# A change to a kernel

A Trainium2 kernel in raw Bass. Each change is traced through the code before it is run; then its result is given, and at the end why.

## The inputs

From the reference program:

~~~python
kernel_name = 'mk_macaron_d1_jaxref_r8_966d9e'
~~~

The reference program's inputs, by name, type and shape:

~~~text
L0_attn_hidden_states: float32 [16, 256, 128]
L0_attn_Wq: float32 [128, 128]
L0_attn_Wk: float32 [128, 128]
L0_attn_Wv: float32 [128, 128]
L0_attn_Wb: float32 [128, 4]
L0_attn_conv_q_w: float32 [128, 4]
L0_attn_conv_k_w: float32 [128, 4]
L0_attn_conv_v_w: float32 [128, 4]
L0_attn_ms_w3: float32 [128, 3]
L0_attn_ms_w15: float32 [128, 15]
L0_attn_ms_w31: float32 [128, 31]
L0_attn_kernel_mix_w: float32 [96, 32]
L0_attn_channel_mixer_w: float32 [128, 128]
L0_attn_fusion_w1: float32 [140, 256]
L0_attn_fusion_b1: float32 [256]
L0_attn_fusion_w2: float32 [256, 12]
L0_attn_fusion_b2: float32 [12]
L0_attn_o_norm_w: float32 [32]
L0_attn_Wo: float32 [128, 128]
L0_ffn_gate_w: float32 [8, 128]
L0_ffn_wi_gate: float32 [8, 512, 128]
L0_ffn_wi_up: float32 [8, 512, 128]
L0_ffn_wo: float32 [8, 128, 512]
~~~

## The kernel

This version passes the check below. Parts that the changes do not touch are left out, as marked.

~~~python
from contextlib import ExitStack
import numpy as np
import concourse.bass as bass
from concourse import mybir
F32 = mybir.dt.float32
F32R = mybir.dt.float32r
BF16 = mybir.dt.bfloat16
U32 = mybir.dt.uint32
ALU = mybir.AluOpType
ACT = mybir.ActivationFunctionType
AX = mybir.AxisListType
P = 128
BATCH, SEQ, D = 16, 256, 128
H, DH = 4, 32
CHUNK = 32
NT = BATCH * SEQ // P
TPP = 4
NPAIR = NT // TPP
# ... lines 19 to 21 left out
E, TOPK, F = 8, 2, 512
CAP = int(BATCH * SEQ / E * 1.25)
SLOTS = E * CAP
CT = CAP // P
HALF = CAP // 2
# ... lines 27 to 34 left out
GRP = 8
YB = NT
SEQS = GRP * P // SEQ
HALVES = 2
HCH = NCH // HALVES
# ... lines 40 to 43 left out
NGRP = NT // GRP
# ... lines 45 to 50 left out
C_TRASH = C_TOKEN + NT
C_END = C_TRASH + 2 * CT
ROW = D + 1 + TOPK
WIDE = ROW + D
NX = 4
OPEN_TILES = 3
SPARE = 2 * CT * P
NTOK = BATCH * SEQ
APART = 2 * NTOK
NL = SLOTS // P
S_LANE, S_BASE, S_ROW, S_TILE = 0, P, P + NL, P + NL + 1
# ... lines 62 to 68 stand in the diff
    c[:, C_ID:C_ID + P] = np.eye(P)
    c[:, C_HEAD:C_HEAD + H] = p[:, None] // DH == np.arange(H)[None, :]
    e = np.arange(CHUNK)
    c[:, C_NEG:C_NEG + CHUNK] = -1.0 * (e[None, :] < p[:, None] % CHUNK)
    c[:, C_INC:C_INC + CHUNK] = p[:, None] % CHUNK <= e[None, :]
    c[:, C_IOTA:C_IOTA + E] = np.arange(E)
    c[:, C_TOKEN:C_TOKEN + NT] = p[:, None] + P * np.arange(NT)[None, :] - APART
    c[:, C_TRASH:C_END] = NTOK + p[:, None] + P * np.arange(2 * CT)[None, :]
    return c
def spot_constants():
# ... lines 79 to 82 left out
    c[:, S_TILE:S_END] = P * np.arange(NT)
# ... lines 84 to 87 left out
def bc(ap, shape):
    return ap.to_broadcast(list(shape))
# ... lines 90 to 92 left out
    def sb(self, name, shape, dt=F32):
        return self.ctx.enter_context(self.nc.sbuf_tensor(name, list(shape), dt))
    def ps(self, name, shape, dt=F32):
        return self.ctx.enter_context(self.nc.psum_tensor(name, list(shape), dt))
    def sem(self, name):
        return self.ctx.enter_context(self.nc.semaphore(name))
class Raw:
# ... lines 100 to 132 left out
    def folding(self, pool, k, folded):
        w31 = lambda lag: self.ms31[:, LAGS - 1 - lag:LAGS - lag]
        head = lambda h: slice(h * DH, h * DH + DH)
        wide = lambda ap: bc(ap.unsqueeze(2), [P, H, DH])
# ... lines 137 to 215 left out
    def __init__(self, eng, sem, base=0):
        self.eng, self.sem, self.base, self.n = eng, sem, base, 0
# ... lines 218 to 221 left out
def scatter(pool, k, io, j, sent):
    pool.indirect_dma_start(io.queue, bass.IndirectOffsetOnAxis(ap=k.slot[:, j, 1:2], axis=0),
                            k.xn[:, j, :], None, bounds_check=SLOTS - 1, oob_is_err=False).then_inc(sent, 16)
# ... lines 225 to 227 left out
def gather(pool, table, index, dst, got):
    pool.indirect_dma_start(dst, None, table, bass.IndirectOffsetOnAxis(ap=index, axis=0)).then_inc(got, 16)
# ... lines 230 to 234 left out
def find_spots(dve, link, place, base, lane):
    link(dve.tensor_scalar(base, place, -(P - 1) / 2.0, ROUND, ALU.add, ALU.add))
    link(dve.tensor_scalar(base, base, -ROUND, None, ALU.add))
    link(dve.tensor_tensor(lane, place, base, ALU.subtract))
def mark_spots(dve, link, k, g, base, lane, by_lane, by_base, spots, marked):
    dve.tensor_tensor(by_lane, bc(k.spots[:, S_LANE:S_LANE + P].unsqueeze(1), [P, GRP, P]),
                      bc(lane.unsqueeze(2), [P, GRP, P]), ALU.is_equal)
    link(dve.tensor_tensor(by_base, bc(k.spots[:, S_BASE:S_BASE + NL].unsqueeze(1), [P, GRP, NL]),
                           bc(base.unsqueeze(2), [P, GRP, NL]), ALU.is_equal))
    dve.tensor_scalar(spots[:, :, 0, :], by_base, k.spots[:, S_ROW:S_ROW + 1], None, ALU.mult)
    dve.tensor_tensor(spots[:, :, 1, :], by_base,
                      bc(k.spots[:, S_TILE + g * GRP:S_TILE + (g + 1) * GRP].unsqueeze(2), [P, GRP, NL]),
# ... lines 247 to 255 left out
                            bounds_check=NTOK - 1, oob_is_err=False).then_inc(stored, 16)
def route(nc, io, keep, raw):
    k = keep
    with ExitStack() as ctx:
# ... lines 260 to 270 stand in the diff
        prod, pos = sb("prod", [P, GRP * TOPK, E]), sb("pos", [P, GRP, TOPK])
        place, valid = sb("place", [P, NT, TOPK]), sb("valid", [P, NT, TOPK])
        warm = sb("warm", [P, 2 * P], BF16)
        gap, ratio, share = sb("gap", [P, NT]), sb("ratio", [P, NT]), sb("share", [P, NT, TOPK])
# ... lines 275 to 277 left out
        tri = sb("tri", [P, 2 * P])
        ptr = m.ps("r1_ptr", [P, 2, 512])
        pidle = m.ps("r1_pidle", [P, 512])
        plog = [m.ps(f"r1_plog{i}", [P, 512]) for i in range(2)]
        ppos, plist, pbase = (m.ps("r1_" + n, [P, 512]) for n in ("ppos", "plist", "pbase"))
        chain = sem("chain")
        xgot, cleared, cgot, wiped = [sem(f"xgot{i}") for i in range(NGRP)], sem("cleared"), sem("cgot"), sem("wiped")
        sgot, later = sem("sgot"), sem("later")
        summed, centred = sem("summed"), sem("centred")
        varied, rooted, factored, normed = sem("varied"), sem("rooted"), sem("factored"), sem("normed")
# ... lines 288 to 293 stand in the diff
        block = ctx.enter_context(nc.Block(no_gpsimd_drain=True))
        @block.sync
        def _(sp):
            x = io.x.rearrange("(n p) d -> p n d", p=P)
            def keep_rows(g):
                sp.wait_ge(normed, g + 1)
                sp.dma_start(table_rows(io.table, g), k.xn[:, own(g), :]).then_inc(k.tabled, 16)
            sp.dma_start(k.x[:, own(0), :], x[:, own(0), :]).then_inc(xgot[0], 16)
            sp.dma_start(k.const[:], io.const).then_inc(cgot, 16)
            sp.dma_start(k.gate[:], io.gate).then_inc(cgot, 16)
            sp.dma_start(tri[:], io.tri).then_inc(cgot, 16)
            for g in range(1, NGRP):
                sp.dma_start(k.x[:, own(g), :], x[:, own(g), :]).then_inc(xgot[g], 16)
# ... lines 307 to 319 left out
            keep_rows(2)
            keep_rows(3)
            sp.wait_ge(later, 16 * (len(loads) + 2))
        @block.vector
# ... lines 324 to 336 stand in the diff
                dve.scalar_tensor_tensor(k.gate[:], plist[:, 0:E], -1.0 / D, k.gate[:], ALU.mult, ALU.add).then_inc(centred, 1)
# ... lines 338 to 345 stand in the diff
                for j in range(GRP):
# ... lines 347 to 359 stand in the diff
                link(dve.tensor_tensor(k.count[:], k.count[:], more[:], ALU.add))
                dve.tensor_copy(seen[(g + 1) % 2][:, 0, :], k.count[:])
            def assign(g):
                dve.wait_ge(placed, g + 1)
                link(dve.tensor_tensor(prod[:], ppos[:, 0:GRP * TOPK * E].rearrange("p (a b) -> p a b", b=E),
# ... lines 365 to 371 stand in the diff
                dve.tensor_scalar(k.slot[:, own(g), :], place[:, own(g), :], float(SLOTS), None, ALU.add).then_inc(slotted, 1)
            def mark(g):
                if not g:
                    dve.wait_ge(sgot, 16)
                find_spots(dve, link, place[:, own(g), 0], base[:], lane[:])
                behind(dve, listed, g)
                mark_spots(dve, link, k, g, base[:], lane[:], by_lane[:], by_base[:], spots[:], marked)
            dve.memset(warm[:], 0.0).then_inc(warmed, 1)
            for i, eps in enumerate((LN_EPS, L2_EPS, RMS_EPS)):
                last = dve.memset(k.eps[:, i:i + 1], eps)
            last.then_inc(warmed, 1)
            dve.memset(seen[0][:], 0.0)
# ... lines 384 to 419 stand in the diff
            mark(3)
            dve.wait_ge(listed, NGRP)
            link(dve.tensor_copy(found[:], plist[:, 0:NL]))
            dve.tensor_tensor(k.inv[:], found[:], plist[:, NL:2 * NL], ALU.add).then_inc(indexed, 1)
            dve.wait_ge(based, 1)
            dve.tensor_copy(raw.base[:].rearrange("p a b -> p (a b)"), pbase[:, 0:3 * D])
            dve.wait_ge(powered, 1)
            link(dve.tensor_scalar(gap[:], ratio[:], 1.0, None, ALU.add))
            link(dve.reciprocal(share[:, :, 0], gap[:]))
            link(dve.tensor_tensor(share[:, :, 1], share[:, :, 0], ratio[:], ALU.mult))
            dve.scalar_tensor_tensor(k.share[:], share[:], 0.5, valid[:], ALU.mult, ALU.mult)
# ... lines 431 to 438 stand in the diff
                    last = act.activation(k.xn[:, j, 0:D], k.x[:, j, :], ACT.Identity, bias=offset[:, j:j + 1],
                                          scale=rstd[:, j:j + 1])
                last.then_inc(normed, 1)
            def keep(g):
                for n in range(2):
                    act.wait_ge(turned, g * 2 + n + 1)
                    act.activation(xT[:, n * 512:n * 512 + 512], ptr[:, n, :], ACT.Copy).then_inc(evac, 1)
            act.wait_ge(warmed, 2)
            act.activation(ratio[:, 0:3], k.eps[:], ACT.Sqrt)
# ... lines 448 to 461 stand in the diff
        @block.tensor
        def _(pe):
            def turn(g):
                pe.wait_ge(xgot[g], 16)
                for n in range(2):
                    behind(pe, evac, 2 * g + n - 1 if g else 0)
                    for j in range(4):
                        mm = pe.transpose(ptr[:, n, j * P:j * P + P], k.x[:, g * GRP + n * 4 + j, :],
                                          k.const[:, C_ID:C_ID + P])
                    mm.then_inc(turned, 1)
            def score(g):
                if not g:
                    pe.wait_ge(centred, 1)
                pe.wait_ge(evac, 2 * g + 2)
                behind(pe, ranked, g - 1)
# ... lines 477 to 482 stand in the diff
                pe.matmul(ppos[:, 0:GRP * TOPK * E], k.upper[:], flat, start=True, stop=False)
                for j in range(GRP - 1):
                    pe.matmul(ppos[:, (j + 1) * TOPK * E:GRP * TOPK * E], k.ones[:],
                              bc(flat[:, j:j + 1, :], [P, GRP - 1 - j, TOPK * E]), start=False, stop=False)
                pe.matmul(ppos[:, 0:GRP * TOPK * E], k.ones[:], bc(seen[g % 2][:], [P, GRP, TOPK * E]),
                          start=False, stop=True).then_inc(placed, 1)
            def list_spots(g):
                pe.wait_ge(marked, g + 1)
                for j in range(GRP):
                    at = g * GRP + j
                    mm = pe.matmul(plist[:, 0:2 * NL], by_lane[:, j, :], spots[:, j, :, :].rearrange("p t a -> p (t a)"),
                                   start=(at == 0), stop=(at == NT - 1))
# ... lines 495 to 499 left out
            pe.matmul(plist[:, 0:E], tri[:, P:2 * P], k.gate[:], start=True, stop=True).then_inc(summed, 1)
# ... lines 501 to 518 left out
            count(2)
            keep_clock(pe, k, pidle, 12)
            list_spots(2)
            count(3)
# ... lines 523 to 528 stand in the diff
        def _(pool):
            pool.memset(raw.blank[:], 0.0).then_inc(wiped, 1)
            pool.memset(raw.mixT[:], 0.0).then_inc(wiped, 1)
            pool.memset(raw.w1s[:], 0.0).then_inc(wiped, 1)
            pool.memset(raw.w1t[:], 0.0).then_inc(wiped, 1)
            pool.wait_ge(cleared, 16 * CLEARS)
            for j in range(EARLY):
# ... lines 536 to 561 left out
def experts(nc, io, keep, name, raw=None, spent=None):
    k = keep
    with ExitStack() as ctx:
        m = Memory(nc, ctx)
        sem = lambda s: m.sem(f"{name}_{s}")
        sb = lambda s, shape, dt=F32: m.sb(f"{name}_{s}", shape, dt)
# ... lines 568 to 570 left out
        token = sb("token", [P, TOPK * E, CT], U32)
        factor = None if raw else sb("factor", [P, TOPK * E, CT])
        xhi, xlo = ([sb(f"x{n}{i}", [P, CAP], F32R) for i in range(2)] for n in ("hi", "lo"))
        whi, wlo = ([sb(f"w{n}{i}", [P, 2, F], F32R) for i in range(2)] for n in ("hi", "lo"))
        sg = [sb(f"sg{i}", [P, HALF]) for i in range(2)]
        hid = [sb(f"hid{i}", [P, FT, CAP]) for i in range(2)]
# ... lines 577 to 582 left out
        xgot = [sem(f"xgot{i}") for i in range(NX)]
# ... lines 584 to 594 left out
        NQ = TOPK * E
# ... lines 596 to 598 left out
        TURN_AT = lambda q: 1 if q else 5
        REST_AT = 1
        SPLIT_AT = (3, 5)
        EVAC_AT = (3, 4, 5, 6, 7)
# ... lines 603 to 609 stand in the diff
        def rows_of(q):
            return xs[q % NX]
        def picked_in(buffer, end):
            return len([p for p in range(1, end) if p % NX == buffer])
# ... lines 614 to 639 left out
        def _(sp):
            def load_rows(q):
                c, e = divmod(q, E)
                if q == E:
                    sp.wait_ge(queued, 16 * NT)
                rows_read(sp, q - NX)
                if not c:
                    sp.dma_start(rows_of(q), io.line[e * CAP:(e + 1) * CAP, :].rearrange(
                        "(s p) d -> p s d", p=P)).then_inc(xgot[q % NX], 16)
                    return
                sp.dma_start(rows_of(q)[:, :, 0:ROW], io.queue[e * CAP:(e + 1) * CAP, :].rearrange(
                    "(s p) d -> p s d", p=P)).then_inc(xgot[q % NX], 16)
# ... lines 652 to 660 left out
            def store(q):
                c, e = divmod(q, E)
                sp.wait_ge(rready, CT * (q + 1))
                sp.dma_start(io.rows[e * CAP:(e + 1) * CAP, :].rearrange("(s p) d -> p s d", p=P),
# ... lines 665 to 669 left out
            else:
                sp.wait_ge(k.lined, 16 * NT)
# ... lines 672 to 697 left out
        def _(pe):
            def turn(q, part):
                if q >= LINED:
                    pe.wait_ge(xgot[q % NX], rows_got(q))
                elif q:
                    pe.wait_ge(picked[q % NX], rows_got(q))
                behind(pe, xsplit, 2 * q - 1 + part if q else 0)
# ... lines 705 to 713 left out
            def down(tile):
                q, s = divmod(tile, CT)
                par = q % 2
                if s == 0:
                    pe.wait_ge(hidden, NB * q + (NB if q < LAST else FT))
                    behind(pe, dgot[par], 16 * (q // 2))
                if q == LAST and s == 2:
                    pe.wait_ge(hidden, NB * q + NB)
                behind(pe, rready, tile - 1)
# ... lines 723 to 726 left out
            def gate_up(q, n):
                par = q % 2
                c, f = divmod(n, FT)
                behind(pe, hidden, NB * q + n - 1)
# ... lines 731 to 741 left out
            for q in range(NQ):
                pe.wait_ge(wsplit, 2 * q + 2)
                for n in range(NB):
# ... lines 745 to 754 left out
                    elif q and q < LAST and n in DOWN_AT:
                        down(CT * (q - 1) + DOWN_AT.index(n))
# ... lines 757 to 759 left out
        def _(act):
            def high_rows(q, part):
                act.wait_ge(turned, 2 * q + part + 1)
                cols = slice(FIRST_PART, CAP) if part else slice(0, FIRST_PART)
                act.activation(xhi[q % 2][:, cols], pt[:, part, 0:cols.stop - cols.start], ACT.Copy).then_inc(evac, 1)
            def high(q, i):
# ... lines 766 to 768 left out
                act.activation(whi[par][:, i, :], w[par][:, i, :], ACT.Copy).then_inc(rounded, 1)
# ... lines 770 to 772 left out
            for q in range(NQ):
                for n in range(NB):
                    act.wait_ge(gued, 2 * (q * NB + n) + 1)
                    act.activation(sg[n % 2][:], pg[n % 2][:, 0:HALF], ACT.Silu).then_inc(silued, 1)
                    if q + 1 < NQ and n in SPLIT_AT:
                        high(q + 1, SPLIT_AT.index(n))
# ... lines 779 to 784 left out
        def _(dve):
# ... lines 786 to 789 left out
            def low_rows(q, half):
                par = q % 2
                cols = slice(FIRST_PART, CAP) if half else slice(0, FIRST_PART)
                dve.wait_ge(evac, 2 * q + half + 1)
                if half and q // E in BY_TOKEN:
                    index(q)
                dve.tensor_tensor(xlo[par][:, cols], pt[:, half, 0:cols.stop - cols.start], xhi[par][:, cols],
                                  ALU.subtract).then_inc(xsplit, 1)
            def evacuate(tile):
# ... lines 799 to 806 left out
                elif q < E:
                    dve.scalar_tensor_tensor(rows[q % NR][:, s, :], down_bank(tile), factor[:, q, s:s + 1],
                                             rows_of(q)[:, s, ROW:WIDE], ALU.mult, ALU.add).then_inc(rready, 1)
                else:
                    dve.tensor_scalar(rows[q % NR][:, s, :], down_bank(tile), factor[:, q, s:s + 1], None,
                                      ALU.mult).then_inc(rready, 1)
            def index(q):
                row = rows_of(q)
                if raw:
                    dve.tensor_scalar(token[:, q, :], row[:, :, D], float(APART), None, ALU.add).then_inc(indexed, 1)
                else:
                    dve.tensor_copy(factor[:, q, :], row[:, :, D + 1 + q // E])
                    spare = C_TRASH + q % 2 * CT
                    dve.scalar_tensor_tensor(token[:, q, :], row[:, :, D], float(2 * APART),
# ... lines 821 to 824 left out
            for q in range(NQ):
                for n in range(NB):
# ... lines 827 to 833 left out
                    elif q and q < LAST and n in EVAC_AT:
                        evacuate(CT * (q - 1) + EVAC_AT.index(n))
                    if not q and n == REST_AT:
                        low_rows(0, 1)
                    if q + 1 < NQ and n in ROWS_AT(q):
                        low_rows(q + 1, ROWS_AT(q).index(n))
                    if q + 1 < NQ and n in SPLIT_AT:
                        low_weights(q + 1, SPLIT_AT.index(n))
# ... lines 842 to 844 left out
        def _(pool):
# ... lines 846 to 851 left out
            def fetch(begin, end):
                for j in range(begin, end):
                    gather(pool, io.rows, k.slot[:, j, 0:1], k.xn[:, j, 0:D], k.fetched)
# ... lines 855 to 864 left out
            if raw:
# ... lines 866 to 868 left out
                sent = EARLY
                for q in range(3, E):
# ... lines 871 to 875 left out
                    for _ in range(SENT_WITH[q]):
# ... lines 877 to 879 left out
                assert sent == NT
                for _ in folding:
                    pass
                pool.wait_ge(queued, 16 * NT)
# ... lines 884 to 889 left out
            else:
                for n in range(GRP):
                    pool.wait_ge(hidden, n + 1)
                    send(NT - GRP + n, NT - GRP + n + 1)
# ... lines 894 to 900 left out
def behind(eng, sem, value):
    if value > 0:
        eng.wait_ge(sem, value)
def substitute(eng, link, nmat, inv, prod, first, last, left=0, right=CHUNK):
    for j in range(max(first, left), last):
        own = slice(left, min(j + 1, right))
        shape = [P, CHUNK - 1 - j, own.stop - own.start]
        part = prod[:, 0:shape[1] * shape[2]].rearrange("p (i c) -> p i c", i=shape[1])
        factor = nmat[:, j, j + 1:CHUNK].unsqueeze(2)
        link(eng.tensor_tensor(part, bc(inv[:, j:j + 1, own], shape), bc(factor, shape), ALU.mult))
        rest = inv[:, j + 1:CHUNK, own]
        link(eng.tensor_tensor(rest, rest, part, ALU.add))
def attention(nc, io, keep, spent):
# ... lines 914 to 921 left out
    with ExitStack() as ctx:
        m = Memory(nc, ctx)
        sem = lambda s: m.sem("a_" + s)
        sb = lambda s, shape, dt=F32: m.sb("a_" + s, shape, dt)
        second = k.w[:].rearrange("p a b -> p (a b)")[:, 0:GRP * D].rearrange("p (j d) -> p j d", d=D)
        stat, mv = sb("stat", [P, GRP, 6]), sb("mv", [P, GRP, 2])
        std, rstd = sb("std", [P, GRP]), sb("rstd", [P, GRP])
# ... lines 929 to 958 left out
        top, oss, ors = sb("ltop", [P, HCH * H]), sb("oss", [P, HCH * H]), sb("ors", [P, HCH * H])
# ... lines 960 to 964 left out
        logit = sb("logit", [P, GRP, E])
        best, index = sb("best", [P, GRP, 8]), sb("index", [P, GRP, 8], U32)
        hot = sb("hot", [P, GRP, TOPK, E], BF16)
        seen = [sb(f"seen{i}", [P, 1, TOPK * E], BF16) for i in range(2)]
        more = sb("more", [P, TOPK * E])
        hits, pos = sb("hits", [P, GRP * TOPK, E]), sb("pos", [P, GRP, TOPK])
        place, valid = sb("place", [P, NT, TOPK]), sb("valid", [P, GRP, TOPK])
        gap, ratio, share = sb("gap", [P, GRP]), sb("ratio", [P, GRP]), sb("share", [P, GRP, TOPK])
        offset = sb("offset", [P, GRP])
# ... lines 974 to 984 left out
        combined, varied, rooted, normed = (sem(n) for n in ("combined", "varied", "rooted",
                                                                       "normed"))
        turned, xhigh, xlow = sem("turned"), sem("xhigh"), sem("xlow")
        projected, bprojected, silued, tanhed, squared, sumsq, measured = (
            sem(n) for n in ("projected", "bprojected", "silued", "tanhed", "squared", "sumsq", "measured"))
        ksquared, ksummed, krooted = (sem(n) for n in ("ksquared", "ksummed", "krooted"))
        factored, inverted = sem("factored"), sem("inverted")
# ... lines 992 to 1023 left out
        def _(sp):
# ... lines 1025 to 1030 left out
            for a in range(2, NGRP):
                own = slice(a * GRP, (a + 1) * GRP)
                sp.dma_start(k.xn[:, own, 0:D], rows[:, own, :]).then_inc(loaded[1], 16)
# ... lines 1034 to 1036 left out
            sp.dma_start(io.out[NTOK:, :].rearrange("(n p) d -> p n d", p=P), bc(k.const[:, 0:D].unsqueeze(1), [P, 2 * CT, D])).then_inc(k.written, 16)
# ... lines 1038 to 1041 left out
            for a in range(NGRP):
# ... lines 1043 to 1048 left out
                for half in range(HALVES):
                    behind(sp, zdone, 6 * a + 3 * half - 1)
# ... lines 1051 to 1061 left out
        def _(pool):
            def fetch(a, first=0, last=GRP):
                behind(pool, combined, a)
# ... lines 1065 to 1080 left out
            def invert(a):
# ... lines 1082 to 1084 left out
                pool.wait_ge(factored, a + 1)
# ... lines 1086 to 1090 left out
                for j in range(CHUNK - 1):
                    substitute(pool, steps.done, nmat, inv, prod, j, j + 1)
                    if a >= 2 and j in PUT_AT:
                        put(a - 2, PUT_AT.index(j), PUT_AT.index(j) + 1)
# ... lines 1095 to 1137 left out
            for j in range(OWN, GRP):
                rest = pool.tensor_scalar(k.xn[:, last * GRP + j, 0:D], k.x[:, last * GRP + j, :], rmv[:, j, 0:1],
# ... lines 1140 to 1146 left out
        def _(pe):
            ident = k.const[:, C_ID:C_ID + P]
            def turn(a, halves=(0, 1)):
                for b in halves:
# ... lines 1151 to 1154 left out
                    behind(pe, zkept, 6 * (a - 1) + 3 - b if a else 0)
                    for j in range(4):
                        mm = pe.transpose(pz[:, b, j * P:j * P + P], k.xn[:, a * GRP + b * 4 + j, 0:D], ident)
# ... lines 1158 to 1232 left out
            def lengths(a, b):
                pe.wait_ge(squared, 2 * a + b + 1)
                if not b:
                    behind(pe, mskept, 2 * a - 1)
# ... lines 1237 to 1243 left out
            def turn_values(g, half):
                if half:
                    pe.wait_ge(vkept, 2 * g + 1)
                else:
                    behind(pe, posread, g)
# ... lines 1249 to 1251 left out
            def gram(a, j):
                if not a:
                    pe.wait_ge(silued, 4)
                elif j == 0:
                    pe.wait_ge(silued, UNITS * a + 4)
                    behind(pe, ukept, 2 * a)
                    behind(pe, wkept, 2 * a)
# ... lines 1259 to 1269 left out
            def solve(g, half):
# ... lines 1271 to 1273 left out
                else:
# ... lines 1275 to 1277 left out
                    behind(pe, oscaled, 2 * g)
                    behind(pe, crossed, 2 * g)
# ... lines 1280 to 1309 left out
            def update(g, n):
                if n:
                    pe.wait_ge(subbed, 7 * g + n)
                else:
                    pe.wait_ge(ukept, 2 * g + 1)
                    behind(pe, okept, 2 * g)
                    behind(pe, crossed, 2 * g - 1)
# ... lines 1317 to 1343 left out
            def channels(q):
# ... lines 1345 to 1348 left out
                else:
                    behind(pe, okept, q - 1)
# ... lines 1351 to 1429 left out
            def route_count(r):
# ... lines 1431 to 1434 left out
                pe.matmul(ppos[:, 0:GRP * TOPK * E], k.upper[:], flat, start=True, stop=False)
                for j in range(GRP - 1):
                    pe.matmul(ppos[:, (j + 1) * TOPK * E:GRP * TOPK * E], k.ones[:],
                              bc(flat[:, j:j + 1, :], [P, GRP - 1 - j, TOPK * E]), start=False, stop=False)
                pe.matmul(ppos[:, 0:GRP * TOPK * E], k.ones[:], bc(seen[r % 2][:], [P, GRP, TOPK * E]),
# ... lines 1440 to 1554 left out
        def _(dve):
# ... lines 1556 to 1560 left out
            def combine(a, c):
# ... lines 1562 to 1566 left out
                for j in range(GRP):
                    row = second[:, j, :] if aside else k.xn[:, a * GRP + j, 0:D]
# ... lines 1569 to 1573 left out
            def statistics(a, mv, varied, ahead=()):
                for j in range(GRP):
                    if j not in ahead:
                        last = dve.bn_stats(stat[:, j, :], tile(a, j))
                link(last)
                for j in range(GRP):
                    last = dve.bn_aggr(mv[:, j, :], stat[:, j, :])
                last.then_inc(varied, 1)
            def normalise(a, mv, std, rstd, rooted, normed, first=0, end=GRP):
                dve.wait_ge(rooted, a + 1)
                if not first:
                    link(dve.reciprocal(rstd[:], std[:]))
                for j in range(first, end):
                    last = dve.tensor_scalar(k.xn[:, a * GRP + j, 0:D], tile(a, j), mv[:, j, 0:1], rstd[:, j:j + 1],
                                             ALU.subtract, ALU.mult)
                if end == GRP:
                    last.then_inc(normed, 1)
# ... lines 1591 to 1598 left out
            def open_statistics(b):
                own = range(b * OWN, b * OWN + OWN)
                for j in own:
                    last = dve.bn_stats(stat[:, j, :], tile(0, j))
# ... lines 1603 to 1605 left out
                last.then_inc(varied if b else half_varied, 1)
            def open_normalise(b):
                own = slice(b * OWN, b * OWN + OWN)
                dve.wait_ge(rooted if b else half_rooted, 1)
# ... lines 1610 to 1630 left out
            def cross_values(a):
# ... lines 1632 to 1635 left out
                dve.tensor_tensor(heads, heads, bc(norm[:].unsqueeze(2), [P, NH, DH]), ALU.mult).then_inc(vready, 1)
# ... lines 1637 to 1650 left out
            def mask(a, j):
# ... lines 1652 to 1656 left out
                dve.tensor_tensor(loc[a % 2][:, own, :], part(a % 2),
                                  bc(k.const[:, C_INC:C_INC + CHUNK].unsqueeze(1), lanes), ALU.mult).then_inc(masked, 1)
            def invert_first(first, last):
                dve.wait_ge(factored, 1)
                substitute(dve, link, nmat, inv, flat(u[:]), first, last, 0, SPLIT)
            def factors(a):
# ... lines 1663 to 1665 left out
                dve.transpose(both(nmat[:]), both(low[:])).then_inc(factored, 1)
# ... lines 1667 to 1747 left out
            def rescale(q):
# ... lines 1749 to 1751 left out
                dve.tensor_tensor(by_head(delta[half][:]), by_head(delta[half][:]),
                                  bc(ors[:].unsqueeze(2), [P, HCH * H, DH]), ALU.mult).then_inc(scaled, 1)
# ... lines 1754 to 1758 left out
            def pick(r):
                dve.wait_ge(scored, r + 1)
                scores = po[:, 0, 0:GRP * E] if r == NGRP - 1 else pp[:, 0, 0:GRP * E]
                dve.tensor_copy(logit[:].rearrange("p a b -> p (a b)"), scores).then_inc(read_scores, 1)
# ... lines 1763 to 1771 left out
            def one_hot(r):
                dve.wait_ge(ranked, r + 1)
                link(dve.tensor_tensor(
                    hot[:], bc(k.const[:, C_IOTA:C_IOTA + E].unsqueeze(1).unsqueeze(1), [P, GRP, TOPK, E]),
                    bc(index[:, :, 0:TOPK].unsqueeze(3), [P, GRP, TOPK, E]), ALU.is_equal))
                dve.sem_inc(counted, 1)
                if r + 1 < NGRP:
                    link(dve.tensor_reduce(more[:], hot[:].rearrange("p a b c -> p (b c) a"), AX.X, ALU.add))
                    link(dve.tensor_tensor(k.count[:], k.count[:], more[:], ALU.add))
                    link(dve.tensor_copy(seen[(r + 1) % 2][:, 0, :], k.count[:]))
            def shares(r):
# ... lines 1783 to 1787 left out
                dve.tensor_scalar(k.xn[:, own, D + 1:ROW], share[:], 0.5, None, ALU.mult).then_inc(shared, 1)
            def assign(r):
# ... lines 1790 to 1798 left out
                dve.tensor_scalar(k.slot[:, own, :], place[:, own, :], float(SLOTS), None, ALU.add).then_inc(slotted, 1)
# ... lines 1800 to 1821 left out
            def odd(g, n):
# ... lines 1823 to 1847 left out
                if ahead and not here and n == 4:
                    invert_first(0, 5)
                    dve.wait_ge(rooted, g + 3)
                    link(dve.reciprocal(rstd[:], std[:]))
                    dve.scalar_tensor_tensor(offset[:], mv[:, :, 0], -1.0, rstd[:], ALU.mult, ALU.mult).then_inc(leveled, 1)
# ... lines 1853 to 1948 left out
            dve.scalar_tensor_tensor(offset[:], rmv[:, :, 0], -1.0, rrstd[:], ALU.mult, ALU.mult).then_inc(rfactored, 1)
# ... lines 1950 to 1954 left out
        def _(act):
            def root_rows(a):
                act.wait_ge(varied, a + 1)
                act.activation(std[:], mv[:, :, 1], ACT.Sqrt, bias=k.eps[:, 0:1]).then_inc(rooted, 1)
            def open_root(b):
                own = slice(b * OWN, b * OWN + OWN)
                act.wait_ge(varied if b else half_varied, 1)
                act.activation(std[:, own], mv[:, own, 1], ACT.Sqrt,
                               bias=k.eps[:, 0:1]).then_inc(rooted if b else half_rooted, 1)
            def normalise_rows(a):
                act.wait_ge(leveled, 1)
                for j in range(GRP):
                    last = act.activation(k.xn[:, a * GRP + j, 0:D], k.x[:, a * GRP + j, :], ACT.Identity,
                                          bias=offset[:, j:j + 1], scale=rstd[:, j:j + 1])
                last.then_inc(normed, 1)
            def high_rows(a, b):
                act.wait_ge(turned, 2 * a + b + 1)
                act.activation(xhi[a % 2][:, 2 * b:2 * b + 2, PAD:PAD + SEQ],
                               pz[:, b, :].rearrange("p (s l) -> p s l", s=2), ACT.Copy).then_inc(xhigh, 1)
# ... lines 1974 to 1980 left out
            def tanh_betas(a, b):
                act.wait_ge(bprojected, 2 * a + b + 1)
                raw = low[:].rearrange("p a b -> p (a b)").rearrange("p (n s c) -> p n s c", n=NCH, s=SEQS)
                act.activation(by_seq(raw, b), bank(b), ACT.Tanh, scale=0.5).then_inc(tanhed, 1)
            def square_keys(a):
                act.wait_ge(kkept, a + 1)
                act.activation(inv[:].rearrange("p a b -> p (a b)"), kn[a % 2][:].rearrange("p n s d -> p (n s d)"),
                               ACT.Square).then_inc(ksquared, 1)
            def root_keys(a):
                act.wait_ge(ksummed, a + 1)
                act.activation(norm[:], ksum[:], ACT.Sqrt, bias=k.eps[:, 1:2]).then_inc(krooted, 1)
            def silu_queries(a, b):
# ... lines 1993 to 1997 left out
                act.activation(sq[:], part[:, :, 2 * b:2 * b + 2, :], ACT.Square).then_inc(squared, 1)
            def silu_values(a, unit):
# ... lines 2000 to 2005 left out
                act.activation(vhi[:, 2 * b:2 * b + 2, LAGS - 1:LAGS - 1 + SEQ].rearrange("p s (n c) -> p s n c", n=NCH),
                               by_seq(v32, b), ACT.Copy).then_inc(vhigh, 1)
            def keep_values(g, half):
# ... lines 2009 to 2011 left out
                act.activation(v[:, half * HCH:half * HCH + HCH, :].rearrange("p n d -> p (n d)"), pp[:, 0, :],
                               ACT.Copy).then_inc(vkept, 1)
            def measure(a):
                act.wait_ge(sumsq, 2 * a + 2)
                act.activation(root[:].rearrange("p n h -> p (n h)"), pp[:, 1, 0:NH], ACT.Sqrt,
                               bias=k.eps[:, 1:2]).then_inc(measured, 1)
# ... lines 2018 to 2049 left out
            def keep_scales(q):
                act.wait_ge(chaned, q + 1)
                behind(act, mixed, q - 2)
                act.activation(ms[q % 3][:].rearrange("p n d -> p (n d)"), pp[:, 1, :], ACT.Copy).then_inc(mskept, 1)
            def keep_means(q):
                act.wait_ge(meanturned, q + 1)
                behind(act, hidden, 2 * q)
                act.activation(meanT[:].rearrange("p n s c -> p (n s c)"), pp[0:STACK, 1, :], ACT.Copy,
                               scale=1.0 / DH).then_inc(meankept, 1)
            def gelu(q, f):
# ... lines 2060 to 2062 left out
                act.activation(hdn[:, f, :, :, :], pp[:, f, :].rearrange("p (s n c) -> p n s c", s=SEQS, n=HCH), ACT.Gelu,
                               bias=k.b1[:, f:f + 1]).then_inc(gelued, 1)
# ... lines 2065 to 2069 left out
            def square(q):
                act.wait_ge(mixed, q + 1)
                act.activation(direct[:], delta[q % 2][:], ACT.Square).then_inc(sqd, 1)
            def root_mix(q):
                act.wait_ge(summed, q + 1)
                act.activation(ors[:], oss[:], ACT.Sqrt, bias=k.eps[:, 2:3], scale=1.0 / DH).then_inc(orooted, 1)
            def keep_mixture(q):
                act.wait_ge(oturned, q + 1)
                behind(act, done, q)
                act.activation(oT[:].rearrange("p s n c -> p n s c"),
                               mixback[q % 2].rearrange("p (n s c) -> p n s c", n=HCH, s=SEQS),
                               ACT.Copy).then_inc(okept, 1)
            def route_root(r):
                act.wait_ge(rvaried, r + 1)
                act.activation(rstd1[:], rmv[:, :, 1], ACT.Sqrt, bias=k.eps[:, 0:1]).then_inc(rrooted, 1)
            def route_keep(r, half):
                act.wait_ge(rturned, 2 * r + half + 1)
                bank = pz[:, 0, :] if r == NGRP - 1 and not half else pp[:, 0, :]
                act.activation(x2T[:, half * 512:half * 512 + 512], bank, ACT.Copy).then_inc(revac, 1)
# ... lines 2089 to 2183 left out
            for j in range(OWN):
                rest = act.activation(k.xn[:, last * GRP + j, 0:D], k.x[:, last * GRP + j, :], ACT.Identity,
                                      bias=offset[:, j:j + 1], scale=rrstd[:, j:j + 1])
            rest.then_inc(rnormed, 1)
            route_power(last)
class Kept:
    def __init__(self, m):
# ... lines 2191 to 2201 left out
        self.eps = m.sb("eps", [P, 3])
# ... lines 2203 to 2207 left out
        self.xn, self.x = self.wide[:, :, 0:ROW], self.wide[:, :, ROW:WIDE]
# ... lines 2209 to 2211 left out
        self.stored = [[m.sem(f"stored{c}{i}") for i in range(4)] for c in range(TOPK)]
# ... lines 2213 to 2227 left out
        self.tri = given("tri")
# ... lines 2229 to 2288 left out
~~~

## The check

Each version is built for the chip and then run in the instruction-level simulator with its race detector on. The run must end, and the outputs must be finite and agree with the reference within bounds. A version can fail by a data race, a semaphore race, a deadlock, NaN or inf, wrong values, a read of memory that it has not written, or a refusal by the build. The simulator fills memory that was never written with NaN and refuses most reads of bytes that still belong to an earlier tile. The race detector takes semaphore waits and drains, with what follows from them, as order. Queue order serves between TensorE's matmuls and transposes, except in the row-tile case below; on another engine it does not order a compute instruction's write after an earlier compute instruction's read, whatever the distance. It also counts as data races, when nothing orders them, two engines on one PSUM bank and 32-partition quadrant, reads included; two matmuls from different row tiles of one tiling mode into one bank and quadrant; and two Pool instructions in which different Q7 cores both read or both write the same 16 partitions, the cores being counted from each operand's start partition. A wait on an engine's compute instruction covers its earlier compute instructions. Most reads of SBUF or PSUM bytes last written under another tensor's name are refused, padding included.

## Change 1, to the kernel above

~~~diff
--- before.py
+++ after.py
@@ -62,7 +62,7 @@
 S_END = S_TILE + NT
 CLEARS = 2
 ROUND = 1.5 * 2.0 ** 30
-EARLY = 22
+EARLY = 18
 def shape_constants():
     c = np.zeros((P, C_END), np.float32)
     p = np.arange(P)
@@ -260,11 +260,12 @@
         m = Memory(nc, ctx)
         sem = lambda s: m.sem("r1_" + s)
         sb = lambda s, shape, dt=F32: m.sb("r1_" + s, shape, dt)
-        stat, mv = sb("stat", [P, GRP, 6]), sb("mv", [P, NT, 2])
+        stat, mv = sb("stat", [P, GRP, 6]), sb("mv", [P, GRP, 2])
         std, rstd, offset = sb("std", [P, NT]), sb("rstd", [P, NT]), sb("offset", [P, NT])
+        level, spread = sb("level", [P, NT]), sb("spread", [P, NT])
         xT = sb("xT", [P, GRP * P])
         logit = sb("logit", [P, GRP, E])
-        top, index = sb("top", [P, NT, 8]), sb("index", [P, GRP, 8], U32)
+        top, index = sb("top", [P, NT, 8]), [sb(f"index{i}", [P, GRP, 8], U32) for i in range(2)]
         hot = sb("hot", [P, GRP, TOPK, E], BF16)
         seen = [sb(f"seen{i}", [P, 1, TOPK * E], BF16) for i in range(2)]
         more = sb("more", [P, TOPK * E])
@@ -288,6 +289,7 @@
         turned, evac, scored, gapped, powered = (sem(n) for n in ("turned", "evac", "scored", "gapped", "powered"))
         ranked, counted, placed, slotted = sem("ranked"), sem("counted"), sem("placed"), sem("slotted")
         mgot, based, warmed, indexed = sem("mgot"), sem("based"), sem("warmed"), sem("indexed")
+        totalled, levelled, squared = sem("totalled"), sem("levelled"), sem("squared")
         marked, listed = sem("marked"), sem("listed")
         def own(g):
             return slice(g * GRP, (g + 1) * GRP)
@@ -324,13 +326,13 @@
         def _(dve):
             steps = Steps(dve, chain)
             link = steps.done
-            def statistics(g):
-                dve.wait_ge(xgot[g], 16)
+            def first_statistics():
+                dve.wait_ge(xgot[0], 16)
                 for j in range(GRP):
-                    last = dve.bn_stats(stat[:, j, :], k.x[:, g * GRP + j, :])
+                    last = dve.bn_stats(stat[:, j, :], k.x[:, j, :])
                 link(last)
                 for j in range(GRP):
-                    last = dve.bn_aggr(mv[:, g * GRP + j, :], stat[:, j, :])
+                    last = dve.bn_aggr(mv[:, j, :], stat[:, j, :])
                 last.then_inc(varied, 1)
             def centre():
                 dve.wait_ge(summed, 1)
@@ -338,8 +340,11 @@
             def factor(g):
                 dve.wait_ge(rooted, g + 1)
                 link(dve.reciprocal(rstd[:, own(g)], std[:, own(g)]))
-                dve.scalar_tensor_tensor(offset[:, own(g)], mv[:, own(g), 0], -1.0, rstd[:, own(g)],
-                                         ALU.mult, ALU.mult).then_inc(factored, 1)
+                if g:
+                    dve.tensor_tensor(offset[:, own(g)], level[:, own(g)], rstd[:, own(g)], ALU.mult).then_inc(factored, 1)
+                else:
+                    dve.scalar_tensor_tensor(offset[:, own(g)], mv[:, :, 0], -1.0, rstd[:, own(g)],
+                                             ALU.mult, ALU.mult).then_inc(factored, 1)
             def rank(g):
                 dve.wait_ge(scored, g + 1)
                 link(dve.tensor_copy(logit[:].rearrange("p a b -> p (a b)"), plog[g % 2][:, 0:GRP * E]))
@@ -347,13 +352,13 @@
                     last = dve.max(top[:, g * GRP + j, :], logit[:, j, :])
                 link(last)
                 for j in range(GRP):
-                    last = dve.max_index(index[:, j, :], top[:, g * GRP + j, :], logit[:, j, :])
+                    last = dve.max_index(index[g % 2][:, j, :], top[:, g * GRP + j, :], logit[:, j, :])
                 last.then_inc(ranked, 1)
             def one_hot(g):
                 dve.wait_ge(ranked, g + 1)
                 link(dve.tensor_tensor(
                     hot[:], bc(k.const[:, C_IOTA:C_IOTA + E].unsqueeze(1).unsqueeze(1), [P, GRP, TOPK, E]),
-                    bc(index[:, :, 0:TOPK].unsqueeze(3), [P, GRP, TOPK, E]), ALU.is_equal))
+                    bc(index[g % 2][:, :, 0:TOPK].unsqueeze(3), [P, GRP, TOPK, E]), ALU.is_equal))
                 dve.sem_inc(counted, 1)
             def tally(g):
                 link(dve.tensor_reduce(more[:], hot[:].rearrange("p a b c -> p (b c) a"), AX.X, ALU.add))
@@ -365,7 +370,7 @@
                                        hot[:].rearrange("p a b c -> p (a b) c"), ALU.mult))
                 link(dve.tensor_reduce(pos[:].rearrange("p a b -> p (a b)"), prod[:], AX.X, ALU.add))
                 dve.tensor_scalar(valid[:, own(g), :], pos[:], float(CAP), None, ALU.is_lt)
-                link(dve.scalar_tensor_tensor(place[:, own(g), :], index[:, :, 0:TOPK], float(CAP), pos[:],
+                link(dve.scalar_tensor_tensor(place[:, own(g), :], index[g % 2][:, :, 0:TOPK], float(CAP), pos[:],
                                               ALU.mult, ALU.add))
                 link(dve.scalar_tensor_tensor(place[:, own(g), :], place[:, own(g), :], -float(SLOTS), valid[:, own(g), :],
                                               ALU.add, ALU.mult))
@@ -384,36 +389,33 @@
             dve.memset(k.slot[:], 0)
             dve.memset(k.xn[:, :, D + 1:ROW], 0.0)
             link(dve.memset(k.count[:], 0.0))
-            statistics(0)
+            first_statistics()
             centre()
             dve.wait_ge(cgot, 48)
             dve.tensor_copy(k.upper[:], tri[:, 0:P])
             dve.tensor_copy(k.ones[:], tri[:, P:2 * P])
             dve.tensor_copy(k.xn[:, :, D], k.const[:, C_TOKEN:C_TOKEN + NT])
             factor(0)
-            statistics(1)
-            factor(1)
             rank(0)
             one_hot(0)
             tally(0)
-            statistics(2)
+            rank(1)
             assign(0)
-            rank(1)
-            factor(2)
-            statistics(3)
             one_hot(1)
             tally(1)
+            factor(1)
             mark(0)
-            factor(3)
             assign(1)
             rank(2)
-            mark(1)
             one_hot(2)
             tally(2)
+            factor(2)
+            mark(1)
             assign(2)
             rank(3)
+            factor(3)
+            one_hot(3)
             mark(2)
-            one_hot(3)
             link(dve.tensor_tensor(gap[:], top[:, :, 1], top[:, :, 0], ALU.subtract))
             dve.tensor_tensor(gap[:], gap[:], rstd[:], ALU.mult).then_inc(gapped, 1)
             assign(3)
@@ -431,8 +433,22 @@
         @block.scalar
         def _(act):
             def root(g):
-                act.wait_ge(varied, g + 1)
-                act.activation(std[:, own(g)], mv[:, own(g), 1], ACT.Sqrt, bias=k.eps[:, 0:1]).then_inc(rooted, 1)
+                if g:
+                    act.wait_ge(squared, g)
+                    act.activation(std[:, own(g)], spread[:, own(g)], ACT.Sqrt, bias=k.eps[:, 0:1],
+                                   scale=1.0 / D).then_inc(rooted, 1)
+                else:
+                    act.wait_ge(varied, 1)
+                    act.activation(std[:, own(g)], mv[:, :, 1], ACT.Sqrt, bias=k.eps[:, 0:1]).then_inc(rooted, 1)
+            def squares(g):
+                act.wait_ge(totalled, g)
+                act.activation(level[:, own(g)], pbase[:, 3 * D:3 * D + GRP], ACT.Copy,
+                               scale=-1.0 / D).then_inc(levelled, 1)
+                act.wait_ge(levelled, g)
+                for j in range(g * GRP, (g + 1) * GRP):
+                    last = act.activation(k.xn[:, j, 0:D], k.x[:, j, :], ACT.Square, bias=level[:, j:j + 1],
+                                          accum_out=spread[:, j:j + 1])
+                last.then_inc(squared, 1)
             def normalise(g):
                 act.wait_ge(factored, g + 1)
                 for j in range(g * GRP, (g + 1) * GRP):
@@ -448,14 +464,17 @@
             keep(0)
             root(0)
             keep(1)
+            normalise(0)
+            squares(1)
             root(1)
-            normalise(0)
             keep(2)
+            normalise(1)
+            squares(2)
             root(2)
-            normalise(1)
             keep(3)
+            normalise(2)
+            squares(3)
             root(3)
-            normalise(2)
             normalise(3)
             act.wait_ge(gapped, 1)
             act.activation(ratio[:], gap[:], ACT.Exp).then_inc(powered, 1)
@@ -477,6 +496,12 @@
                 for j in range(GRP):
                     mm = pe.matmul(plog[g % 2][:, j * E:j * E + E], xT[:, j * P:j * P + P], k.gate[:], start=True, stop=True)
                 mm.then_inc(scored, 1)
+                if g:
+                    behind(pe, levelled, g - 1)
+                    for j in range(GRP):
+                        mm = pe.matmul(pbase[:, 3 * D + j:3 * D + j + 1], xT[:, j * P:j * P + P], tri[:, P:P + 1],
+                                       start=True, stop=True)
+                    mm.then_inc(totalled, 1)
             def count(g):
                 pe.wait_ge(counted, g + 1)
                 flat = hot[:].rearrange("p a b c -> p a (b c)")
@@ -523,6 +548,7 @@
             keep_clock(pe, k, pidle, 10)
             list_spots(3)
             pe.wait_ge(mgot, 16 * H)
+            pe.wait_ge(levelled, NGRP - 1)
             raw.mix(pe, k, pbase).then_inc(based, 1)
             keep_clock(pe, k, pidle, 18)
         @block.gpsimd
@@ -603,7 +629,7 @@
         LAST = NQ - 1
         LINE_PARTS = 4
         LINED = E if raw else 1
-        SENT_WITH = (0, 0, 0, 0, 2, 2, 3, 3)
+        SENT_WITH = (0, 0, 0, 1, 3, 3, 3, 4)
         FETCHED_WITH = (3, 3, 3, 3, 3, 1, 0, 0)
         BY_TOKEN = (1,) if raw else (0, 1)
         PLAIN = 0
~~~

### Trace

Step 1. The hunks in order.
- `EARLY` goes from 22 to 18.
- `mv` shrinks to `[P, GRP, 2]`. `level` and `spread` `[P, NT]` are new. `index` becomes two buffers.
- Three semaphores are new: `totalled`, `levelled`, `squared`.
- `statistics(g)` becomes `first_statistics()`, for group 0 only.
- `factor(g)` takes `level` for g > 0.
- `rank`, `one_hot` and `assign` use `index[g % 2]`.
- The DVE call order changes.
- ACT `root` reads `spread` for g > 0. `squares(g)` is new, and the ACT order changes.
- PE `score(g)` gains eight one-column matmuls into `pbase[:, 384:392]`.
- PE waits `levelled >= 3` before `raw.mix`.
- `SENT_WITH` changes.

Step 2. Counts. NT = 4096/128 = 32. The old split was 22 + (2+2+3+3) = 32. The new one is 18 + (1+3+3+3+4) = 32, with q from 3 to 7, so `assert sent == NT` holds. The body at q = 3 and its stepping of `folding` are left out, so nothing is concluded from them.

Step 3. Arithmetic. `xT[:, j*P:j*P+P]` holds feature by token. `tri[:, P:P+1]` is one column of the block that `centre` treats as plain ones, scaling by -1/D afterwards. The output is a row sum per token. `level` = -sum/D = -mean. Square with bias `level` gives (x-mean)^2, and `accum_out` gives its sum in `spread`. `std` = sqrt(spread/D + eps), and `offset` = level*rstd = -mean*rstd. This equals the bn_stats form. Each `spread` column has its own instruction, so no sum runs across rows.

Step 4. Operand rules. The matmul is fp32 SBUF by fp32 SBUF, 128 columns stationary, N = 1, output at byte 1536 of one 2 KiB bank, ending at column 392 < 512. ACT reads PSUM and writes SBUF, which is legal. Copy with a float scale and activation with a [P,1] bias are legal forms. Each matmul has `start=True`. By the Trainium skill's PSUM page that clears the bits of the whole bank but not the data, so the earlier columns keep their sums, and no group is open in that bank.

Step 5. Bank `pbase`: can PE write while ACT reads? At g=1 there is no earlier reader. At g=2 PE waits `levelled >= 1`, at g=3 `levelled >= 2`. ACT reads after `totalled >= g`. `raw.mix` follows `pe.wait_ge(levelled, NGRP - 1)`, which is 3, the last read. DVE reads after `based`. No pair is left open.

Step 6. xT: `keep(g+1)` overwrites it after waiting only on `turned`. Do the added matmuls get read in time? `keep(1)` has nothing before it that depends on `score(0)` except `turned >= 3`, so the passing PE order must have `score(g)` before `turn(g+1)`. The added matmuls sit inside `score(g)`, and a wait on a later PE instruction covers them.

Step 7. The x loads. DVE no longer waits `xgot[1..3]`. ACT `squares(g)` reads `k.x` after `totalled`, which PE signals after `turn(g)` with `pe.wait_ge(xgot[g], 16)`. `normalise(g)` follows. The order is transitive.

Step 8. ACT scratch `k.xn[:, j, 0:D]`. `squares(g)` writes it and `normalise(g)` writes it again on the same engine. `normalise` waits `factored >= g+1`, DVE waited `rooted >= g+1`, and `root` waited `squared >= g`. That covers the pair. Rows reach `keep_rows(g)` only after `normed >= g+1`. The DVE memset and token column touch D and above. `level` is read by Square after `act.wait_ge(levelled, g)`, `spread` after `squared`. DVE reads `level` after `rooted`, which follows. `mv` is only group 0: `mv[:, :, 1]` is [P,8] against `own(0)`, also 8.

Step 9. DVE hazards under the new order. `rank(1)` runs before `assign(0)`; it writes `index[1]`, and `assign(0)` reads `index[0]`. `rank(2)` writes `index[0]` after `assign(0)`'s linked reads; `rank(3)` writes `index[1]` after `assign(1)`. `logit` is rewritten by `rank(1)` after `one_hot(0)` waited `ranked >= 1`, and likewise each later time. `hot`: `one_hot(1)` follows `assign(0)` with `placed >= 1` and its linked read; `one_hot(3)` follows `assign(2)`, `placed >= 3`. `seen[0]`, rewritten by `tally(1)`, was read by `count(0)`, covered by `placed >= 1`. `seen[1]`, rewritten by `tally(2)`, was read by `count(1)`, covered by `assign(1)`. `k.count` is read unlinked by `tally(0)`'s copy; `rank(1)`'s link comes before the next write. `by_lane` and `spots` are guarded by `listed >= g`.

Step 10. Deadlock, first trips. DVE: `factor(0)` needs `rooted` 1, which ACT gives after `keep(0)`. ACT: `keep(1)`, `normalise(0)` (factored 1), `squares(1)` (totalled 1, from `score(1)`, which needs evac 4 from `keep(1)`). Then `root(1)`, `keep(2)`. DVE: `rank(1)` needs scored 2; `assign(0)` needs `count(0)`, fed by `one_hot(0)`; `factor(1)` needs rooted 2. These resolve.

Step 11. Middle trip. `score(3)` needs evac 8 from `keep(3)`, which now follows `squares(2)` and `normalise(1)`, hence `factor(1)`, hence `assign(0)`, hence `count(0)`. Could the unprinted PE order put `count(0)` after `score(3)`? `score(3)` has `behind(pe, ranked, 2)`, and in the passing DVE order `rank(1)` stood after `assign(0)`, so `count(0)` already preceded it. `mark(1)` now needs `factor(2)`, which needs `score(2)`. The old `mark(1)` stood after `rank(2)`, so `score(2)` precedes `list_spots(1)`.

Step 12. Last trip. PE prints `count(2)`, `list_spots(2)`, `count(3)`, `list_spots(3)`. DVE: `mark(1)`, `assign(2)` (placed 3), `rank(3)`, `factor(3)` (rooted 4, through `totalled` 3 and factored 3), `one_hot(3)`, `mark(2)`. `list_spots(2)` gets marked 3, then `count(3)` has counted 4. The gap product reads `rstd` after `factor(3)`'s linked reciprocal. ACT reaches `gapped` after `normalise(3)`. The chain ends.

Step 13. Space. `mv` frees 192 B, and `level`, `spread` and `index` add 512 B: about 320 B net per partition. The total cannot be formed. Three semaphores are added.

Step 14. Weighing. No fault was found. The riskiest access is the PE write of `pbase` columns against ACT's read, closed by `behind(pe, levelled, g - 1)` and `pe.wait_ge(levelled, NGRP - 1)`. Residual risk lies in the unprinted Pool lines around `EARLY` and `SENT_WITH`. The forecast is a pass.

Verdict before the run: it passes the check (chance of passing: 83 in 100).

### Result

The version passed the check.

## Why change 1 passed

A near version failed with a data race:

~~~text
PsumBankConflict: PSUM bank conflict (core 0): DVE READ(r1_plog1) and the earlier PE WRITE(r1_plog1) both use PSUM bank 4, partitions 0-31, and nothing orders them: the earlier instruction is PE instruction #77 and engine DVE is only synchronized with PE instructions through #69.
Prior Instruction I-557 :  PE Matmult out=[dt.float32@r1_plog1_set+71:[[512, 128], [1, 1]]] in=[dt.float32@r1_tri_set+128:[[256, 128], [1, 1]], dt.float32@r1_xT_set+896:[[1024, 128], [1, 128]]] start_tensor_calc=True stop_tensor_calc=True tile_size=(128, 128) tile_position=(0, 0)  update:S[r1_totalled]++1
[cut]
~~~

From that version to this one (the hunks that bear on the fault; 4 others are left out):

~~~diff
--- before.py
+++ after.py
@@ -443,5 +443,5 @@
             def squares(g):
                 act.wait_ge(totalled, g)
-                act.activation(level[:, own(g)], plog[g % 2][:, GRP * E:GRP * E + GRP], ACT.Copy,
+                act.activation(level[:, own(g)], pbase[:, 3 * D:3 * D + GRP], ACT.Copy,
                                scale=-1.0 / D).then_inc(levelled, 1)
                 act.wait_ge(levelled, g)
@@ -494,11 +494,11 @@
                 pe.wait_ge(evac, 2 * g + 2)
                 behind(pe, ranked, g - 1)
-                behind(pe, levelled, g - 2)
                 for j in range(GRP):
                     mm = pe.matmul(plog[g % 2][:, j * E:j * E + E], xT[:, j * P:j * P + P], k.gate[:], start=True, stop=True)
                 mm.then_inc(scored, 1)
                 if g:
+                    behind(pe, levelled, g - 1)
                     for j in range(GRP):
-                        mm = pe.matmul(plog[g % 2][:, GRP * E + j:GRP * E + j + 1], xT[:, j * P:j * P + P], tri[:, P:P + 1],
+                        mm = pe.matmul(pbase[:, 3 * D + j:3 * D + j + 1], xT[:, j * P:j * P + P], tri[:, P:P + 1],
                                        start=True, stop=True)
                     mm.then_inc(totalled, 1)
@@ -549,4 +549,5 @@
             list_spots(3)
             pe.wait_ge(mgot, 16 * H)
+            pe.wait_ge(levelled, NGRP - 1)
             raw.mix(pe, k, pbase).then_inc(based, 1)
             keep_clock(pe, k, pidle, 18)
~~~

The weakest place is where the row sums of `score(g)` land, because `scored` is raised before the eight matmuls that produce them. Raising it releases DVE's `rank(g)`, which reads `plog[g % 2]`.

The near version wrote the sums into that same bank, at `plog[g % 2][:, GRP * E + j:GRP * E + j + 1]`. Its message fits exactly: DVE is synchronised through PE #69, while PE #77, eight matmuls later and carrying the `r1_totalled` update, writes column 71 of `r1_plog1` in bank 4. Disjoint columns do not help. The check's rule, which the Trainium skill's PSUM page also states for the chip, is that two engines must not be unordered on one bank and quadrant.

This version writes `pbase[:, 3 * D + j:3 * D + j + 1]`, a separate 2 KiB tensor. DVE reads it only after `dve.wait_ge(based, 1)`. ACT reads the sums after `act.wait_ge(totalled, g)`. PE overwrites them only after `behind(pe, levelled, g - 1)`, and `raw.mix` starts only after `pe.wait_ge(levelled, NGRP - 1)`, which is 3. Every pair on that bank is therefore ordered. Removing one of these waits alone: not run.

The trace in hindsight. Step 5 decided it: it gives the ACT and DVE reads of `pbase` and the PE waits 1, 2 and 3. It did not spell out that `rank(g)` reads `plog` while the sums are still being written, which is why the separate bank matters. Recounted: 18 + 14 = 32 sends, columns 384 to 391, and 320 B net growth. Steps 2, 6 and 11 rest partly on left-out Pool and PE lines, and step 3 on the unprinted contents of `tri`. The pass settles, for the simulator, the PE order that steps 6 and 11 inferred, the split of sends, the value of the `tri` column and the fit in space.

To carry over. When matmuls are added behind one that already signals a reader, check whether their output shares that reader's PSUM bank and quadrant; if it moves to another bank, check every reader and the next writer there against a semaphore.
